# A change to a kernel

A Trainium2 kernel in Tile. Each change is traced through the code before it is run; then its result is given, and at the end why.

## The inputs

From the reference program:

~~~python
kernel_name = 'mk_gnn_ffn_d2_gnn_r16_6a7632'
~~~

The reference program's inputs, by name, type and shape:

~~~text
x: float32 [3125, 256]
src: int32 [50000]
dst: int32 [50000]
L0_gnn_W: float32 [256, 512]
L0_gnn_b: float32 [256]
L0_ffn_Wg: float32 [8, 256]
L0_ffn_bg: float32 [8]
L0_ffn_W1: float32 [8, 1024, 256]
L0_ffn_b1: float32 [8, 1024]
L0_ffn_W2: float32 [8, 256, 1024]
L0_ffn_b2: float32 [8, 256]
L1_gnn_W1: float32 [256, 256]
L1_gnn_W2: float32 [256, 256]
L1_gnn_b: float32 [256]
L1_ffn_router_w: float32 [8, 256]
L1_ffn_w1: float32 [8, 256, 256]
L1_ffn_b1: float32 [8, 256]
L1_ffn_w2: float32 [8, 256, 256]
L1_ffn_b2: float32 [8, 256]
~~~

## The kernel

This version passes the check below. Parts that the changes do not touch are left out, as marked.

~~~python
from contextlib import ExitStack
import concourse.bass as bass
import concourse.tile as tile
from concourse import mybir
from concourse.masks import make_identity
from concourse._compat import with_exitstack
F32 = mybir.dt.float32
F16 = mybir.dt.float16
BF16 = mybir.dt.bfloat16
I32 = mybir.dt.int32
AF = mybir.ActivationFunctionType
OP = mybir.AluOpType
AX = mybir.AxisListType
P = 128
D = 256
N = 3125
T = (N + P - 1) // P
LAST = N - (T - 1) * P
E = 50000
LA = 1
CD = (E + P - 1) // P
GE = 31
GP = GE + 1
NG = (CD + GE - 1) // GE
GC = 20
NK = (E + T * (P - 1)) // P
KC = 416
NE = 8
H = 1024
HC = H // P
# ... lines 31 to 49 stand in the diff
def groups(n, size, first=0):
    return [(a, min(a + size, n)) for a in range(first, n, size)]
def broadcast_rows(ap, n):
    return bass.AP(tensor=ap.tensor, offset=ap.offset, ap=[[0, P], [1, n]])
@with_exitstack
def gnn_ffn_kernel(ctx: ExitStack, tc: tile.TileContext, x, src_a, src_d, dst_d, dst_row,
# ... lines 56 to 58 left out
    PSUM = bass.MemoryType.PSUM
    const = ctx.enter_context(tc.tile_pool(name="const", bufs=1))
    keep = ctx.enter_context(tc.tile_pool(name="keep", bufs=1))
# ... lines 62 to 64 left out
    def bank(shape, dtype, tag, bufs=2):
        return psum.tile(shape, dtype, tag=tag, name=tag, bufs=bufs)
    X = keep.tile([P, T, D], F32)
# ... lines 68 to 74 left out
    nc.sync.dma_start(out=X[:LAST, T - 1, :], in_=x[(T - 1) * P:, :])
    ident = const.tile([P, P], F32)
    make_identity(nc, ident)
    eps = const.tile([P, 1], F32)
    nc.vector.memset(eps, EPS)
    iota_i = const.tile([P, KC], I32)
    nc.gpsimd.iota(iota_i, pattern=[[1, KC]], base=0, channel_multiplier=0)
    iota_f = const.tile([P, KC], F32)
    nc.vector.tensor_copy(iota_f, iota_i)
    iota_h = const.tile([P, KC], F16)
# ... lines 85 to 90 stand in the diff
                            pattern=[[1, NE], [-1, NE]], channel_multiplier=0)
    before = const.tile([P, NE, NE], BF16)
    nc.vector.tensor_copy(before, before_f)
    upper = const.tile([P, P], F32)
    nc.gpsimd.memset(upper, 1.0)
    nc.gpsimd.affine_select(out=upper, in_=upper, compare_op=OP.is_gt, fill=0.0, base=0,
                            pattern=[[1, P]], channel_multiplier=-1)
    upper_b = const.tile([P, P], BF16)
    nc.vector.tensor_copy(upper_b, upper)
    ones_f = const.tile([P, P], F32)
# ... lines 101 to 110 left out
    row2 = const.tile([P, 2], F32)
    nc.vector.tensor_copy(row2, rowi)
    real = const.tile([P, 1], F32)
# ... lines 114 to 123 left out
    fconst = of_first.enter_context(tc.tile_pool(name="fconst", bufs=1, side="right", reuse_waits="tile"))
# ... lines 125 to 145 left out
    with tc.tile_pool(name="edges", bufs=2) as ep:
# ... lines 147 to 156 left out
        qi = ep.tile([P, NG * GE], I32, bufs=1)
# ... lines 158 to 162 left out
        qb = ep.tile([P, NG, GP], BF16, bufs=1)
# ... lines 164 to 214 left out
        last = ep.tile([P, T], F32, bufs=1)
# ... lines 216 to 281 left out
    def top2(tp, n, score, score_exp, comb, best, sel):
        shape = [P, n, NE, NE]
        mine = score[:, :, :, None].to_broadcast(shape)
        other = score[:, :, None, :].to_broadcast(shape)
# ... lines 286 to 297 left out
        nc.vector.scalar_tensor_tensor(comb, rank, 1.5, score_exp, OP.is_lt, OP.mult)
# ... lines 299 to 301 left out
        nc.vector.tensor_reduce(total, comb, AX.X, OP.add)
        nc.vector.tensor_scalar(total, total, 1e-12, None, OP.max)
        nc.vector.reciprocal(total, total)
        nc.vector.tensor_mul(comb, comb, total[:, :, None].to_broadcast([P, n, NE]))
    class Routed:
# ... lines 307 to 312 stand in the diff
            pass
        return r
# ... lines 315 to 320 stand in the diff
        else:
            nc.vector.tensor_tensor(score, pl, bias[:, None, :].to_broadcast([P, n, NE]), OP.add)
        high = rp.tile([P, n], F32, name="high")
        nc.vector.tensor_reduce(high, score, AX.X, OP.max)
        ex = rp.tile([P, n, NE], F32, name="ex")
        nc.vector.tensor_tensor(ex, score, high[:, :, None].to_broadcast([P, n, NE]), OP.subtract)
        nc.scalar.activation(ex, ex, AF.Exp)
        comb = rp.tile([P, n, NE], F32, name="comb")
        best = rp.tile([P, n, NE], F32, name="best")
        sel = rp.tile([P, n, NE], F32, name="sel")
        if softmax_first:
            total = rp.tile([P, n], F32, name="total")
            nc.vector.tensor_reduce(total, ex, AX.X, OP.add)
            nc.vector.reciprocal(total, total)
            nc.vector.tensor_mul(ex, ex, total[:, :, None].to_broadcast([P, n, NE]))
            yield
            yield from top2(rp, n, ex, ex, comb, best, sel)
        else:
            yield
            yield from top2(rp, n, score, ex, comb, best, sel)
        if t1 == T:
            nc.vector.tensor_scalar(sel[:, n - 1, :], sel[:, n - 1, :], real, None, OP.mult)
# ... lines 343 to 350 stand in the diff
        yield
        yield
        count = rp.tile([P, NE * n], F32, name="count")
        nc.vector.tensor_copy(count, pp[:, 1].rearrange("p e t -> p (e t)"))
        upto = rp.tile([P, NE, n], F32, name="upto")
        flat = upto.rearrange("p e t -> p (e t)")
        nc.vector.tensor_tensor_scan(flat, ones_f[:, 0:1].to_broadcast([P, NE * n]), count, 0.0,
                                     OP.mult, OP.add)
        yield
        ends = upto[:, :, n - 1]
# ... lines 361 to 472 stand in the diff
        rows = ytab.shape[0]
        whole = rows // P
        zero = zeros[:, None, :].to_broadcast([P, whole, D])
        tc.keep_in_program_order(
            nc.sync.dma_start(out=ytab[:whole * P, :].rearrange("(p r) d -> p r d", p=P), in_=zero))
        if rows > whole * P:
            tc.keep_in_program_order(nc.sync.dma_start(out=ytab[whole * P:, :], in_=zeros[:rows - whole * P, :]))
    def score(sp, h, t0, t1, pl, Wt, xtab, also=None, kept=None, queue=nc.sync):
        first = HALVES[h][0]
        mv = norm_stats(lambda t: X[:, t, :], list(range(t0, t1)), "x")
# ... lines 483 to 487 left out
        for a, b in groups(t1 - t0, 2):
            pt = bank([P, 2, KD, P], F32, "tr")
# ... lines 490 to 494 left out
            for i in range(a, b):
                for k in range(KD):
                    nc.tensor.matmul(pl[:, t0 + i - first, :], hT[:, i - a, k, :], Wt[:, k, :],
                                     start=(k == 0), stop=(k == KD - 1))
        if kept is None:
            queue.dma_start(out=xtab[(t0 - first) * P:(t1 - first) * P, :].rearrange("(t p) d -> p t d", p=P),
                            in_=xn[:, :t1 - t0, :])
    def alone(dma, table, fresh=False):
        group = f"{table.name}{fresh}"
        tc.declare_no_dep(dma.ins, group=group, reason="other rows of the table")
# ... lines 505 to 617 stand in the diff
    def results(fp, h, r, ytab, t0, t1, over=False, bufs=2):
        first = HALVES[h][0]
        y2 = fp.tile([P, 2, 2, D], F32, name="y2", bufs=bufs)
        if not r.listed:
# ... lines 622 to 628 stand in the diff
        whole = min(t1, T - 1)
        if whole > t0:
            nc.sync.dma_start(out=y2[:, :whole - t0],
                              in_=ytab[2 * (t0 - first) * P:2 * (whole - first) * P, :]
                              .rearrange("(t p i) d -> p t i d", p=P, i=2))
        if t1 == T:
            nc.sync.dma_start(out=y2[:LAST, T - 1 - t0],
                              in_=ytab[2 * (T - 1 - first) * P:, :].rearrange("(p i) d -> p i d", i=2))
        return y2
# ... lines 638 to 643 left out
    def combine_all(fp, h, r, ytab, over, then=lambda t0, t1: None, bufs=2):
        for t0, t1 in groups(HALVES[h][1], 2, HALVES[h][0]):
            y2 = results(fp, h, r, ytab, t0, t1, over, bufs)
# ... lines 647 to 649 left out
    def store(t0, t1):
        whole = min(t1, T - 1)
# ... lines 652 to 660 left out
    qs = keep.tile([P, GW * P], BF16)
    cs = keep.tile([P, GW * P], BF16)
    def windows():
        with tc.tile_pool(name="windows", bufs=1, reuse_waits="tile") as wp:
# ... lines 665 to 706 left out
            of = wp.tile([P, GW, P], I32, name="w1")
# ... lines 708 to 711 left out
            low = wp.tile([P, GW, P], I32, name="w2")
# ... lines 713 to 730 left out
            for g0, g1 in groups(GW, 4):
                for dst, src in ((qs3, qf), (cs3, code)):
                    pt = bank([P, 4, P], F32, "tr")
# ... lines 734 to 737 left out
    def total_in(sp, into):
# ... lines 739 to 741 left out
        for _ in range(8):
            yield
        nc.vector.tensor_scalar(some_in, degin, 0.5, None, OP.is_gt)
        all_in = sp.tile([P, 1], F32, name="all_in")
        nc.vector.tensor_reduce(all_in, degin, AX.X, OP.add)
        yield
        yield
        pa = bank([1, 1], F32, "sb", 1)
        nc.tensor.matmul(pa, all_in, ones_f[:, 0:1], start=True, stop=True)
        yield
        nc.vector.tensor_scalar(missed, pa, -1.0, float(E), OP.mult, OP.add)
# ... lines 753 to 769 stand in the diff
            yield
        for i in range(2 * t0, 2 * t1):
            t = i // 2
            make(i + 1)
            hq, hc = hots.pop(i)
            if i % 2 == 0:
                at = hp.tile([P, T, P], BF16, name="at")
            g0 = i % 2 * n
# ... lines 778 to 784 stand in the diff
            if i % 2:
                nc.scalar.dma_start(out=atab[t], in_=at.rearrange("p i d -> p (i d)"))
    weights1 = (fW1, fb1, fW2, fb2)
    weights2 = (mw1, mb1, mw2, mb2)
    tabs1 = [tables(h, 1) for h in range(2)]
# ... lines 790 to 795 stand in the diff
                for t0, t1 in groups(b, 5, a):
                    first_layer(gp, t0, t1)
                    score(sp, h, t0, t1, pl[h], fWgt, tabs1[h][0])
                    if t0 < 10:
                        clear(tabs1[t0 // 5][1])
                if h == 0:
                    with tc.tile_pool(name="route", bufs=1, reuse_waits="tile") as rp:
                        routed1[0] = route(rp, 0, pl[0], fbgt, False, 1)
        def beside_first():
            yield from windows()
            with tc.tile_pool(name="route", bufs=1, reuse_waits="tile") as rp:
                yield from route_steps(routed1[1], rp, 1, pl[1], fbgt, False, 1)
# ... lines 808 to 814 stand in the diff
        kp = ctx.enter_context(tc.tile_pool(name="parts", bufs=1, side="right", reuse_waits="tile"))
        cp = ctx.enter_context(tc.tile_pool(name="comb1", bufs=2, side="right", reuse_waits="tile"))
        stats = kp.tile([P, T, 2], F32)
        parts = kp.tile([P, T, 3, D], BF16)
        def combine_and_split(h):
            for t0, t1 in groups(HALVES[h][1], 2, HALVES[h][0]):
                y2 = results(cp, h, routed1[h], tabs1[h][1], t0, t1)
                for _ in range(4):
# ... lines 823 to 839 left out
                    line = cp.tile([P, D], F32, name="line")
# ... lines 841 to 847 left out
                for t in range(t0, t1):
                    rest = cp.tile([P, D], F32, name="rest")
                    nc.vector.tensor_sub(rest, lines[t - t0], parts[:, t, 0, :])
                    nc.scalar.copy(parts[:, t, 1, :], rest)
                    rests.append(rest)
                yield
                yield
# ... lines 855 to 867 stand in the diff
        unfit_i = keep.tile([1, 1], I32)
        nc.vector.tensor_copy(unfit_i, unfit)
    def dense(gp, t, s, feat, some, emb, sq):
        both = gp.tile([P, 2, D], F32, name="both", bufs=2)
        nc.vector.scalar_tensor_tensor(both[:, 0, :], s, deg[:, t:t + 1], feat, OP.mult, OP.add)
        nc.vector.scalar_tensor_tensor(both[:, 1, :], s, deg[:, t:t + 1], feat, OP.mult, OP.mult)
        pt = bank([P, 2 * KD, P], F32, "tr")
        for k in range(2 * KD):
            nc.tensor.transpose(pt[:, k, :], both[:, k // KD, (k % KD) * P:(k % KD + 1) * P], ident)
        hT = gp.tile([P, 2 * KD, P], F32, name="hT4", bufs=2)
        nc.scalar.copy(hT, pt)
        po = bank([P, D], F32, "y")
        for k in range(2 * KD):
            nc.tensor.matmul(po, hT[:, k, :], (hW1t if k < KD else hW2t)[:, k % KD, :],
# ... lines 882 to 888 stand in the diff
        nc.scalar.activation(sq[:, :n], sq[:, :n], AF.Sqrt)
        nc.vector.tensor_scalar(sq[:, :n], sq[:, :n], 1e-12, None, OP.max)
        nc.vector.reciprocal(sq[:, :n], sq[:, :n])
        for t in range(t0, t1):
            nc.vector.scalar_tensor_tensor(X[:, t, :], emb[:, t - t0, :], sq[:, t - t0, :],
                                           X[:, t, :], OP.mult, OP.add)
    def plus_normed(t, xn):
        nc.gpsimd.tensor_add(X[:, t, :], X[:, t, :], xn)
    def to_the_end():
        tabs2 = [tables(h, 2, bool(h)) for h in range(2)]
        routed2 = [Routed(False), Routed()]
        with tc.tile_pool(name="ahead", bufs=6, side="right", reuse_waits="tile") as ap, \
                tc.tile_pool(name="prod", bufs=1, reuse_waits="tile") as gp:
            at = {}
            def load(t):
                if t % 8 < 6:
                    at[t] = ap.tile([P, T, P], BF16, name="at")
                else:
                    at[t] = gp.tile([P, T, P], BF16, name="at2", bufs=2)
                nc.sync.dma_start(out=at[t].rearrange("p i d -> p (i d)"), in_=atab[t])
# ... lines 909 to 915 left out
            def finish_tile(sp, t, s):
# ... lines 917 to 924 left out
                if t == t1 - 1:
# ... lines 926 to 931 left out
                    if h == 0 and t1 == HALVES[0][1]:
                        r = routed2[0]
                        with tc.tile_pool(name="route2", bufs=1, reuse_waits="tile") as rp:
# ... lines 935 to 945 left out
            with tc.tile_pool(name="score2", bufs=1, reuse_waits="tile") as sp:
                pairs = groups(T, 2)
                for n, batch in enumerate([pairs[:4]] + [[p] for p in pairs[4:]]):
# ... lines 949 to 961 left out
                    for (i0, i1), some in turns:
                        for i in range(i0, i1):
                            for a, b in some:
                                for t in range(a, b):
                                    for k in range(3):
                                        nc.tensor.matmul(sums[a][:, t - a, :], at[t][:, i, :],
# ... lines 968 to 970 left out
                        for t in range(a, b):
                            finish_tile(sp, t, sums[a][:, t - a, :])
        with tc.tile_pool(name="ffn2", bufs=3, side="right", reuse_waits="tile") as fp:
            def beside_third():
# ... lines 975 to 981 stand in the diff
                    for _ in range(3):
                        yield
                    for t in range(t0, t1):
# ... lines 985 to 1012 stand in the diff
            local = op.tile([P, KC], F32)
            dtile = op.tile([1, KC], I32)
            with tc.tile_pool(name="sort", bufs=1) as sp:
                def work(tag, dtype, n=CD):
                    return sp.tile([P, KC], dtype, tag=tag, name=tag)[:, :n]
                def sort_steps():
                    di = di_all
                    si = si_all
                    ti = work("i2", I32)
# ... lines 1022 to 1057 left out
                    ptile = bank([1, KC], F32, "tr")
# ... lines 1059 to 1117 left out
            with tc.tile_pool(name="gnn2", bufs=1) as gp:
# ... lines 1119 to 1124 left out
                        line = gp.tile([P, D + 1], F32, name="line", bufs=2)
# ... lines 1126 to 1132 left out
                for k0, k1 in groups(NK, GK):
                    _, at = nc.values_load_multi_w_load_instructions(
                        dtile[0:1, k0:k1], engines=[mybir.EngineType.DVE], min_val=0, max_val=T - 1,
                        skip_runtime_bounds_check_because="a count of tiles, held to T - 1")
                    for k in range(k0, k1):
                        g = gp.tile([P, D + 1], F32, bufs=12)
                        nc.gpsimd.indirect_dma_start(
                            out=g, out_offset=None, in_=table,
                            in_offset=bass.IndirectOffsetOnAxis(ap=idx[:, k:k + 1], axis=0))
# ... lines 1142 to 1147 left out
                for t0, t1 in groups(T, 5):
                    emb = gp.tile([P, 5, D], F32, name="emb", bufs=2)
                    sq = gp.tile([P, 5, 1], F32, name="sq", bufs=2)
                    some = gp.tile([P, 5, 1], F32, name="some", bufs=2)
                    nc.vector.tensor_scalar(some[:, :t1 - t0], acc[:, t0:t1, D:], 0.5, None, OP.is_gt)
                    for t in range(t0, t1):
                        i = t - t0
                        dense(gp, t, acc[:, t, :D], feat[:, t, :], some[:, i, :], emb[:, i, :], sq[:, i, :])
                    unit(emb, sq, t0, t1)
        tabs2 = [tables(h, 2) for h in range(2)]
        routed2 = []
        for h, (a, b) in enumerate(HALVES):
            with tc.tile_pool(name="score2", bufs=2, reuse_waits="tile") as sp, tc.tile_pool(name="route2", bufs=1, reuse_waits="tile") as rp:
                pl = bank([P, b - a, NE], F32, "sb", 1)
# ... lines 1162 to 1173 stand in the diff
    with fits_all.Else():
        to_the_end_by_edges()
def _layout(i):
    import numpy as np
    def lanes(a, n):
# ... lines 1179 to 1203 left out
def kernel(**inputs):
# ... lines 1205 to 1209 left out
    for name, a in _layout({k: np.asarray(v) for k, v in inputs.items()}).items():
        a = np.ascontiguousarray(a)
        arrays[f"in_{name}"] = a
        args.append(nc.dram_tensor(f"in_{name}", a.shape, mybir.dt.from_np(a.dtype), kind="ExternalInput").ap())
    args.append(nc.dram_tensor("out", [N, D], F32, kind="ExternalOutput").ap())
# ... lines 1215 to 1218 left out
~~~

## The check

Each version is built for the chip and then run in the instruction-level simulator with its race detector on. The run must end, and the outputs must be finite and agree with the reference within bounds. A version can fail by a data race, a semaphore race, a deadlock, NaN or inf, wrong values, a read of memory that it has not written, or a refusal by the build. The simulator fills memory that was never written with NaN and refuses most reads of bytes that still belong to an earlier tile. Tile gives a tile its slot at its first write; tiles of one tag take their slots in the order in which the code first writes them, while other ready work may be reordered; a deadlock over slots is found when the kernel is built.

## Change 1, to the kernel above

~~~diff
--- before.py
+++ after.py
@@ -31,19 +31,23 @@
 KD = D // P
 EPS = 1e-5
 assert NK <= KC
-S = 256
-SH = S // P
-HALVES = ((0, 13), (13, T))
-SETS = 16
-ALL = 20
-NL = ALL * SH
+HALVES = ((0, 14), (14, T))
+UNITS = (4, 3)
+FIXED = [NE * u for u in UNITS]
+SX = 2
+XS = 10
 def tokens(h):
     t0, t1 = HALVES[h]
     return min(t1 * P, N) - t0 * P
-assert all((2 * tokens(h) + NE * (S - 1)) // S <= ALL for h in range(2))
+def extra(h):
+    each = tokens(h) - UNITS[h] * P
+    return max(min(-(-each // (SX * P)) * m, (2 * tokens(h) - m * (UNITS[h] * P - SX * P + 1)) // (SX * P))
+               for m in range(1, NE + 1))
+assert max(extra(h) for h in range(2)) <= XS
 W = 4
 GT = P // W
 GW = (T * GT + P - 1) // P
+SG = GT // 2
 B = 32
 NB = (E - P) // B + 2
 BL = (E + B - 1) // B
@@ -85,6 +89,8 @@
     nc.vector.tensor_copy(iota_h, iota_i)
     iota_b = const.tile([P, P], BF16)
     nc.vector.tensor_copy(iota_b, iota_i[:, :P])
+    spread_g = const.tile([P, P, SG], BF16)
+    nc.vector.tensor_copy(spread_g, iota_i[:, :P, None].to_broadcast([P, P, SG]))
     before_f = const.tile([P, NE, NE], F32)
     nc.gpsimd.memset(before_f, 1.0)
     nc.gpsimd.affine_select(out=before_f, in_=before_f, compare_op=OP.is_gt, fill=0.0, base=0,
@@ -307,6 +313,11 @@
         def __init__(self, listed=True):
             self.listed = listed
             self.done = False
+            self.lists = {}
+        def column(self, c):
+            for (a, b), lists in self.lists.items():
+                if a <= c < b:
+                    return [x[:, c - a:c - a + 1] for x in lists]
     def route(*args, listed=True):
         r = Routed(listed)
         for _ in route_steps(r, *args):
@@ -315,6 +326,7 @@
     def route_steps(r, rp, h, pl, bias, softmax_first, layer):
         t0, t1 = HALVES[h]
         n = t1 - t0
+        room = float(UNITS[h] * P)
         score = rp.tile([P, n, NE], F32, name="score")
         if bias is None:
             nc.vector.tensor_copy(score, pl)
@@ -343,8 +355,8 @@
             nc.vector.tensor_scalar(best[:, n - 1, :], best[:, n - 1, :], real, None, OP.mult)
         selb = rp.tile([P, NE, n], BF16, name="selb")
         nc.vector.tensor_copy(selb, sel.rearrange("p t e -> p e t"))
-        for _ in range(3):
-            yield
+        yield
+        yield
         pp = bank([P, 2, NE, n], F32, "sa", 1)
         nc.tensor.matmul(pp[:, 0], upper_b, selb, start=True, stop=True)
         nc.tensor.matmul(pp[:, 1], all_b, selb, start=True, stop=True)
@@ -361,112 +373,131 @@
         many = rp.tile([P, NE], F32, name="many")
         nc.vector.tensor_copy(many[:, 0:1], ends[:, 0:1])
         nc.vector.tensor_sub(many[:, 1:], ends[:, 1:], ends[:, :NE - 1])
-        yield
-        manyi = rp.tile([P, NE], I32, name="manyi")
-        nc.vector.tensor_scalar(manyi, many, float(S - 1), None, OP.add)
-        nc.vector.tensor_scalar(manyi, manyi, S.bit_length() - 1, None, OP.arith_shift_right)
-        sets = rp.tile([P, NE], F32, name="sets")
-        nc.vector.tensor_copy(sets, manyi)
-        yield
-        last = rp.tile([P, NE], F32, name="last")
-        nc.vector.tensor_tensor_scan(last, ones_f[:, :NE], sets, 0.0, OP.mult, OP.add)
-        r.over = keep.tile([1, 1], F32, tag=f"over{layer}{h}", name="over")
-        nc.vector.tensor_scalar(r.over, last[0:1, NE - 1:], -float(SETS), 0.0, OP.add, OP.max)
-        yield
         shift = rp.tile([P, NE], F32, name="shift")
-        nc.vector.tensor_sub(shift, last, sets)
-        nc.vector.tensor_scalar(shift, shift, float(S), None, OP.mult)
+        nc.vector.tensor_scalar(shift, iota_f[:, :NE], room, None, OP.mult)
+        stop = rp.tile([P, NE], F32, name="stop")
+        nc.vector.tensor_scalar(stop, shift, room - 0.5, None, OP.add)
         nc.vector.tensor_sub(shift[:, 1:], shift[:, 1:], ends[:, :NE - 1])
         yield
+        extrai = rp.tile([P, NE], I32, name="extrai")
+        nc.vector.tensor_scalar(extrai, many, -room, 0.0, OP.add, OP.max)
+        nc.vector.tensor_scalar(extrai, extrai, SX * P - 1, None, OP.add)
+        nc.vector.tensor_scalar(extrai, extrai, (SX * P).bit_length() - 1, None, OP.arith_shift_right)
+        extras = rp.tile([P, NE], F32, name="extras")
+        nc.vector.tensor_copy(extras, extrai)
+        r.last = keep.tile([P, NE], F32, tag=f"last{layer}{h}", name="last")
+        nc.vector.tensor_tensor_scan(r.last, ones_f[:, :NE], extras, 0.0, OP.mult, OP.add)
+        r.over = r.last[0:1, NE - 1:]
+        yield
+        away = rp.tile([P, NE], F32, name="away")
+        nc.vector.tensor_sub(away, r.last, extras)
+        nc.vector.tensor_scalar(away, away, float(SX * P), FIXED[h] * P - 0.5, OP.mult, OP.add)
+        nc.vector.tensor_sub(away, away, stop)
         place = rp.tile([P, NE, n], F32, name="place")
         nc.vector.tensor_sub(place.rearrange("p e t -> p (e t)"), flat, count)
         nc.vector.tensor_add(place, place, pp[:, 0])
+        yield
         nc.vector.tensor_add(place, place, shift[:, :, None].to_broadcast([P, NE, n]))
-        yield
-        past = rp.tile([1, ALL, NE], F32, name="past")
-        nc.vector.tensor_tensor(past, iota_f[0:1, :ALL, None].to_broadcast([1, ALL, NE]),
-                                last[0:1, None, :].to_broadcast([1, ALL, NE]), OP.is_ge)
-        who = rp.tile([1, ALL], F32, name="who")
-        nc.vector.tensor_reduce(who, past, AX.X, OP.add)
-        r.expert = keep.tile([1, ALL], I32, tag=f"expert{layer}{h}", name="expert")
-        nc.vector.tensor_scalar(r.expert, who, float(NE - 1), None, OP.min)
-        yield
+        past = rp.tile([P, NE, n], F32, name="past")
+        nc.vector.tensor_tensor(past, place, stop[:, :, None].to_broadcast([P, NE, n]), OP.is_gt)
+        nc.vector.tensor_mul(past, past, away[:, :, None].to_broadcast([P, NE, n]))
+        nc.vector.tensor_add(place, place, past)
         one = [best, rp.tile([P, n, NE], F32, name="second")]
         nc.vector.tensor_sub(one[1], sel, best)
-        at = rp.tile([P, 2, n], F32, name="at")
-        r.weight = keep.tile([P, 2, n], F32, tag=f"weight{layer}{h}", name="weight")
+        r.at = keep.tile([P, 2, n], F32, tag=f"at{layer}{h}", name="at")
         for i in range(2):
             yield
             got = rp.tile([P, n, NE], F32, name="got")
             nc.vector.tensor_mul(got, one[i], place.rearrange("p e t -> p t e"))
-            nc.vector.tensor_reduce(at[:, i, :], got, AX.X, OP.add)
-            got = rp.tile([P, n, NE], F32, name="got")
-            nc.vector.tensor_mul(got, one[i], comb)
-            nc.vector.tensor_reduce(r.weight[:, i, :], got, AX.X, OP.add)
-        yield
-        r.weight_x = keep.tile([P, 2, n], F32, tag=f"weightx{layer}{h}", name="weight_x")
-        nc.vector.scalar_tensor_tensor(r.weight_x, at, float(SETS * S) - 0.5, r.weight, OP.is_gt, OP.mult)
+            nc.vector.tensor_reduce(r.at[:, i, :], got, AX.X, OP.add)
+        yield
+        def weights():
+            r.weight = keep.tile([P, 2, n], F32, tag=f"weight{layer}{h}", name="weight")
+            for i in range(2):
+                got = rp.tile([P, n, NE], F32, name="got")
+                nc.vector.tensor_mul(got, one[i], comb)
+                nc.vector.tensor_reduce(r.weight[:, i, :], got, AX.X, OP.add)
+                yield
+            r.weight_x = keep.tile([P, 2, n], F32, tag=f"weightx{layer}{h}", name="weight_x")
+            nc.vector.scalar_tensor_tensor(r.weight_x, r.at, FIXED[h] * P - 0.5, r.weight, OP.is_gt, OP.mult)
         if not r.listed:
-            nc.vector.tensor_sub(r.weight, r.weight, r.weight_x)
             assert t1 < T
             r.place = keep.tile([P, 2, n], I32, tag=f"place{layer}{h}", name="place")
             r.place_y = keep.tile([P, 2, n], I32, tag=f"placey{layer}{h}", name="place_y")
-            nc.vector.tensor_copy(r.place, at)
-            nc.vector.tensor_scalar(r.place_y, at, float(SETS * S - 1), None, OP.min)
+            nc.vector.tensor_copy(r.place, r.at)
+            nc.vector.tensor_scalar(r.place_y, r.at, float(FIXED[h] * P - 1), None, OP.min)
+            yield from weights()
+            nc.vector.tensor_sub(r.weight, r.weight, r.weight_x)
             r.done = True
             return
         if t1 == T:
-            away = rp.tile([P, 1], F32, name="away")
-            nc.vector.tensor_scalar(away, real, -float(NL * P), float(NL * P), OP.mult, OP.add)
-            nc.vector.tensor_scalar(at[:, :, n - 1], at[:, :, n - 1], away, None, OP.add)
+            none = rp.tile([P, 1], F32, name="none")
+            nc.vector.tensor_scalar(none, real, -float(1 << 15), float(1 << 15), OP.mult, OP.add)
+            nc.vector.tensor_scalar(r.at[:, :, n - 1], r.at[:, :, n - 1], none, None, OP.add)
+        yield from list_steps(r, rp, h, layer, 0, FIXED[h])
+        yield from weights()
+        r.done = True
+        yield
+    def list_steps(r, rp, h, layer, c0, c1):
+        t0, t1 = HALVES[h]
+        n = t1 - t0
+        nl = c1 - c0
         ati = rp.tile([P, 2, n], I32, name="ati")
-        nc.vector.tensor_copy(ati, at)
+        nc.vector.tensor_copy(ati, r.at)
         qi = rp.tile([P, 2, n], I32, name="qi")
         nc.vector.tensor_scalar(qi, ati, P - 1, None, OP.bitwise_and)
         qb = rp.tile([P, 2, n], BF16, name="qb")
         nc.vector.tensor_copy(qb, qi)
         nc.vector.tensor_scalar(qi, ati, 7, None, OP.arith_shift_right)
         cb = rp.tile([P, 2, n], BF16, name="cb")
-        nc.vector.tensor_copy(cb, qi)
+        nc.vector.tensor_scalar(cb, qi, -float(c0), None, OP.add)
         cols = []
         for i in range(2):
             yield
-            lane = rp.tile([P, n, P], BF16, name=f"lane{i}")
-            for a, b in groups(n, 7):
-                nc.vector.tensor_tensor(lane[:, a:b], qb[:, i, a:b, None].to_broadcast([P, b - a, P]),
-                                        iota_b[:, None, :].to_broadcast([P, b - a, P]), OP.is_equal)
-                yield
-            col = rp.tile([P, n, 2, NL], BF16, name=f"col{i}")
-            nc.vector.tensor_tensor(col[:, :, 1, :], cb[:, i, :, None].to_broadcast([P, n, NL]),
-                                    iota_b[:, None, :NL].to_broadcast([P, n, NL]), OP.is_equal)
-            nc.vector.tensor_tensor(col[:, :, 0, :], col[:, :, 1, :],
-                                    iota_b[:, 1:n + 1, None].to_broadcast([P, n, NL]), OP.mult)
-            nc.vector.tensor_scalar(col[:, :, 1, :], col[:, :, 1, :], row2[:, i:i + 1], None, OP.mult)
+            lane = rp.tile([P, P, n], BF16, name=f"lane{i}")
+            nc.vector.tensor_tensor(lane, qb[:, i, None, :].to_broadcast([P, P, n]), spread_g[:, :, :n], OP.is_equal)
+            yield
+            col = rp.tile([P, 2, nl, n], BF16, name=f"col{i}")
+            nc.vector.tensor_tensor(col[:, 1], cb[:, i, None, :].to_broadcast([P, nl, n]), spread_g[:, :nl, :n],
+                                    OP.is_equal)
+            nc.vector.tensor_tensor(col[:, 0], col[:, 1],
+                                    iota_b[:, None, 1:n + 1].to_broadcast([P, nl, n]), OP.mult)
+            nc.vector.tensor_scalar(col[:, 1], col[:, 1], row2[:, i:i + 1], None, OP.mult)
             cols.append((lane, col))
-        for _ in range(3):
-            yield
-        pt = bank([P, 2, NL], F32, "sa", 1)
+        for _ in range(2):
+            yield
+        pt = bank([P, 2, nl], F32, "sa", 1)
         for i, (lane, col) in enumerate(cols):
             for t in range(n):
-                nc.tensor.matmul(pt, lane[:, t, :], col[:, t], start=(i + t == 0), stop=(i + t == n))
-            yield
-        yield
-        low = rp.tile([P, NL], F32, name="low")
+                nc.tensor.matmul(pt, lane[:, :, t], col[:, :, :, t], start=(i + t == 0), stop=(i + t == n))
+            yield
+        yield
+        low = rp.tile([P, nl], F32, name="low")
         nc.vector.tensor_scalar(low, pt[:, 1, :], -float(2 * P), None, OP.add)
-        which = rp.tile([P, NL], F32, name="which")
+        which = rp.tile([P, nl], F32, name="which")
         nc.vector.scalar_tensor_tensor(which, pt[:, 0, :], float(2 * P), low, OP.mult, OP.add)
-        r.put = keep.tile([P, NL], I32, tag=f"put{layer}{h}", name="put")
-        r.take = keep.tile([P, NL], I32, tag=f"take{layer}{h}", name="take")
-        whole = rp.tile([P, NL], I32, name="whole")
+        put = keep.tile([P, nl], I32, tag=f"put{layer}{h}{c0}", name="put")
+        take = keep.tile([P, nl], I32, tag=f"take{layer}{h}{c0}", name="take")
+        whole = rp.tile([P, nl], I32, name="whole")
         nc.vector.tensor_scalar(whole, which, 0.0, None, OP.max)
-        nc.vector.tensor_scalar(r.take, whole, 1, None, OP.arith_shift_right)
-        none = rp.tile([P, NL], F32, name="none")
+        nc.vector.tensor_scalar(take, whole, 1, None, OP.arith_shift_right)
+        none = rp.tile([P, nl], F32, name="no")
         nc.vector.tensor_scalar(none, pt[:, 0, :], 0.5, float(1 << 20), OP.is_lt, OP.mult)
-        nc.vector.tensor_tensor(r.put, which, none, OP.max)
-        r.done = True
-        yield
+        nc.vector.tensor_tensor(put, which, none, OP.max)
+        r.lists[c0, c1] = (take, put)
+    def extra_sets(rp, h, r, layer):
+        past = rp.tile([1, XS, NE], F32, name="xpast")
+        nc.vector.tensor_tensor(past, iota_f[0:1, :XS, None].to_broadcast([1, XS, NE]),
+                                r.last[0:1, None, :].to_broadcast([1, XS, NE]), OP.is_ge)
+        who = rp.tile([1, XS], F32, name="who")
+        nc.vector.tensor_reduce(who, past, AX.X, OP.add)
+        r.expert = keep.tile([1, XS], I32, tag=f"expert{layer}{h}", name="expert")
+        nc.vector.tensor_scalar(r.expert, who, float(NE - 1), None, OP.min)
+        if r.listed:
+            for _ in list_steps(r, rp, h, layer, FIXED[h], FIXED[h] + XS * SX):
+                pass
     def tables(h, layer, listed=True):
-        rows = ((HALVES[h][1] - HALVES[h][0]) * P, 2 * tokens(h)) if listed else (ALL * S, ALL * S)
+        rows = ((HALVES[h][1] - HALVES[h][0]) * P, 2 * tokens(h)) if listed else ((FIXED[h] + XS * SX) * P,) * 2
         return (dram.tile([rows[0], D], F32, name=f"xtab{layer}{h}{int(listed)}"),
                 dram.tile([rows[1], D], F32, name=f"ytab{layer}{h}{int(listed)}"))
     def clear(ytab):
@@ -505,113 +536,139 @@
         tc.add_to_no_dep_group(group, dma.ins)
     ENGINES = {mybir.EngineType.PE, mybir.EngineType.DVE, mybir.EngineType.Activation,
                mybir.EngineType.Pool, mybir.EngineType.SP}
-    def experts(fp, sets, routed, tabs, weights, nh, act, ahead, beside=(), fresh=False, early=0):
+    def fixed(h):
+        return [(h, e, None) for e in range(NE)]
+    def extras_of(h):
+        return [(h, None, x) for x in range(XS)]
+    def load_weights(fp, weights, nh, e, got, part):
         W1, b1, W2, b2 = weights
+        if part == 0:
+            w1 = fp.tile([P, KD, nh * P], F32, name="w1")
+            nc.sync.dma_start(out=w1, in_=W1[e].rearrange("e (k p) h -> p (e k) h", p=P))
+            bt = fp.tile([P, 1, nh], F32, name="bt", bufs=3)
+            nc.sync.dma_start(out=bt, in_=b1[:, e, :])
+            got += [w1, bt]
+        else:
+            w2 = fp.tile([P, nh, D], F32, name="w2")
+            nc.sync.dma_start(out=w2, in_=W2[e].rearrange("e (c p) d -> p (e c) d", p=P))
+            b2t = fp.tile([P, D], F32, name="b2t", bufs=3)
+            nc.sync.dma_start(out=b2t, in_=b2[e, :].to_broadcast([P, D]))
+            got += [w2, b2t]
+    def experts(fp, sets, routed, tabs, weights, nh, act, beside=(), fresh=False, early=0, loaded=None,
+                now=None, room=8):
         lead = 2 if nh > 2 else 3
         beside = list(beside)
-        who, loaded, taken, turned = {}, {}, {}, {}
+        loaded = {} if loaded is None else loaded
+        who, turned = {}, {}
+        taken = {}
+        at = [0, 0]
+        todo = []
+        for k, (h, e, x) in enumerate(sets):
+            first, n = (UNITS[h] * e, UNITS[h]) if x is None else (FIXED[h] + SX * x, SX)
+            todo += [(k, first + j, j, n) for j in range(n)]
+        def units(k):
+            h, e, x = sets[k]
+            return (UNITS[h] * e, UNITS[h]) if x is None else (FIXED[h] + SX * x, SX)
         def slot():
             for b in beside:
                 next(b, None)
         def expert(k):
-            h, s = sets[k]
-            if (h, s) not in who:
-                mine = [i for g, i in sets if g == h]
+            h, e, x = sets[k]
+            if x is None:
+                return slice(e, e + 1)
+            if (h, x) not in who:
+                mine = [i for g, _, i in sets if g == h and i is not None]
                 _, regs = nc.values_load_multi_w_load_instructions(
                     routed[h].expert[0:1, mine[0]:mine[-1] + 1], engines=[mybir.EngineType.SP],
                     min_val=0, max_val=NE - 1,
                     skip_runtime_bounds_check_because="a count of experts, held to NE - 1")
                 who.update({(h, i): v for i, v in zip(mine, regs)})
-            return bass.ds(who[h, s], 1)
-        def load1(k):
-            if k < len(sets):
-                e = expert(k)
-                w1 = fp.tile([P, KD, nh * P], F32, name="w1")
-                nc.sync.dma_start(out=w1, in_=W1[e].rearrange("e (k p) h -> p (e k) h", p=P))
-                bt = fp.tile([P, 1, nh], F32, name="bt", bufs=3)
-                nc.sync.dma_start(out=bt, in_=b1[:, e, :])
-                loaded[k] = [w1, bt]
-        def load2(k):
-            if k < len(sets):
-                e = expert(k)
-                w2 = fp.tile([P, nh, D], F32, name="w2")
-                nc.sync.dma_start(out=w2, in_=W2[e].rearrange("e (c p) d -> p (e c) d", p=P))
-                b2t = fp.tile([P, D], F32, name="b2t", bufs=3)
-                nc.sync.dma_start(out=b2t, in_=b2[e, :].to_broadcast([P, D]))
-                loaded[k] += [w2, b2t]
-        def take(upto, most):
-            while len(taken) < len(sets) and most:
-                k = len(taken)
-                if k >= (upto if routed[sets[k][0]].listed else upto - ahead + 3):
-                    return
-                h, s = sets[k]
+            return bass.ds(who[h, x], 1)
+        def load(k, part):
+            if k < len(sets) and len(loaded.setdefault(k, [])) == 2 * part:
+                load_weights(fp, weights, nh, expert(k), loaded[k], part)
+        def take(most):
+            while most and at[0] < len(todo):
+                k, c, j, n = todo[at[0]]
+                h = sets[k][0]
                 if not routed[h].done:
                     return
                 if not routed[h].listed:
-                    g = fp.tile([P, SH, D], F32, name="rows", bufs=4)
-                    nc.sync.dma_start(out=g, in_=tabs[h][0][s * S:(s + 1) * S, :].rearrange("(j p) d -> p j d", p=P))
-                    taken[k] = [g[:, j, :] for j in range(SH)]
-                    most -= 1
+                    if at[0] + n > at[1] + 3 * max(UNITS):
+                        return
+                    g = fp.tile([P, max(UNITS), D], F32, name="rows", bufs=4)
+                    nc.sync.dma_start(out=g[:, :n], in_=tabs[h][0][c * P:(c + n) * P, :].rearrange("(j p) d -> p j d", p=P))
+                    taken[k] = [g[:, i, :] for i in range(n)]
+                    at[0] += n
                     continue
-                taken[k] = []
-                for j in range(SH):
-                    c = s * SH + j
-                    g = fp.tile([P, D], F32, name="g", bufs=SH * ahead)
-                    nc.gpsimd.indirect_dma_start(
-                        out=g, out_offset=None, in_=tabs[h][0],
-                        in_offset=bass.IndirectOffsetOnAxis(ap=routed[h].take[:, c:c + 1], axis=0))
-                    taken[k].append(g)
+                if at[0] >= at[1] + room:
+                    return
+                g = fp.tile([P, D], F32, name="g", bufs=room)
+                nc.gpsimd.indirect_dma_start(
+                    out=g, out_offset=None, in_=tabs[h][0],
+                    in_offset=bass.IndirectOffsetOnAxis(ap=routed[h].column(c)[0], axis=0))
+                taken.setdefault(k, []).append(g)
+                at[0] += 1
                 most -= 1
         def turn(k):
             if k < len(sets):
-                px = bank([P, KD, S], F32, "tr")
-                for j in range(SH):
-                    for i in range(KD):
-                        nc.tensor.transpose(px[:, i, j * P:(j + 1) * P], taken[k][j][:, i * P:(i + 1) * P], ident)
-                turned[k] = fp.tile([P, KD, S], F32, name="xs", bufs=2)
-                nc.vector.tensor_copy(turned[k], px)
+                n = units(k)[1]
+                turned[k] = fp.tile([P, KD, max(UNITS) * P], F32, name="xs", bufs=1)
+                for i in range(KD):
+                    px = bank([P, max(UNITS), P], F32, "tr")
+                    for j in range(n):
+                        nc.tensor.transpose(px[:, j, :], taken[k][j][:, i * P:(i + 1) * P], ident)
+                    nc.vector.tensor_copy(turned[k][:, i, :n * P], px[:, :n].rearrange("p j l -> p (j l)"))
+                at[1] += n
         with tc.manual_schedule(engines=ENGINES):
             for _ in range(early):
                 slot()
-            take(1 + ahead, 1)
+            take(units(0)[1])
             for k in range(lead):
-                load1(k)
-                load2(k)
-            take(1 + ahead, ahead)
+                load(k, 0)
+                load(k, 1)
+            take(room)
             turn(0)
-            for k, (h, s) in enumerate(sets):
+            for k, (h, e, x) in enumerate(sets):
+                if now is not None:
+                    now[0] = k
+                c0, n = units(k)
                 w1, bt, w2, b2t = loaded[k]
-                hid = fp.tile([P, nh, S], F32, name="hid", bufs=2)
+                hid = fp.tile([P, nh, max(UNITS) * P], F32, name="hid", bufs=2 if nh == 2 else 1)
                 for c in range(nh):
-                    ph = bank([P, 2, S], F32, "big")
+                    ph = bank([P, max(UNITS) * P], F32, "big")
                     for i in range(KD):
-                        nc.tensor.matmul(ph[:, 0, :], w1[:, i, c * P:(c + 1) * P], turned[k][:, i, :],
+                        nc.tensor.matmul(ph[:, :n * P], w1[:, i, c * P:(c + 1) * P], turned[k][:, i, :n * P],
                                          start=(i == 0), stop=(i == KD - 1))
-                    nc.scalar.activation(hid[:, c, :], ph[:, 0, :], act, bias=bt[:, 0, c:c + 1])
+                        if i == 0 or nh == 2:
+                            slot()
+                    nc.scalar.activation(hid[:, c, :n * P], ph[:, :n * P], act, bias=bt[:, 0, c:c + 1])
                     slot()
-                load1(k + lead)
+                load(k + lead, 0)
                 turn(k + 1)
-                take(k + 2 + ahead, 3)
+                take(1)
                 slot()
-                ys = fp.tile([P, SH, D], F32, name="ys", bufs=3)
-                for j in range(SH):
+                if not routed[h].listed:
+                    ys = fp.tile([P, max(UNITS), D], F32, name="ys", bufs=2)
+                for j in range(n):
                     py = bank([P, D], F32, "y")
                     for c in range(nh):
                         nc.tensor.matmul(py, hid[:, c, j * P:(j + 1) * P], w2[:, c, :],
                                          start=(c == 0), stop=(c == nh - 1))
-                        if c == nh // 2 and nh > 2:
+                        if c % 2 and c < nh - 1:
                             slot()
-                    nc.vector.tensor_add(ys[:, j, :], py, b2t)
+                    y = fp.tile([P, D], F32, name="y", bufs=4) if routed[h].listed else ys[:, j, :]
+                    nc.vector.tensor_add(y, py, b2t)
                     if routed[h].listed:
-                        c = s * SH + j
                         alone(nc.gpsimd.indirect_dma_start(
-                            out=tabs[h][1], out_offset=bass.IndirectOffsetOnAxis(ap=routed[h].put[:, c:c + 1], axis=0),
-                            in_=ys[:, j, :], in_offset=None, bounds_check=2 * tokens(h) - 1, oob_is_err=False),
+                            out=tabs[h][1], out_offset=bass.IndirectOffsetOnAxis(ap=routed[h].column(c0 + j)[1], axis=0),
+                            in_=y, in_offset=None, bounds_check=2 * tokens(h) - 1, oob_is_err=False),
                             tabs[h][1], fresh)
+                    take(1)
                     slot()
-                load2(k + lead)
+                load(k + lead, 1)
                 if not routed[h].listed:
-                    nc.sync.dma_start(out=tabs[h][1][s * S:(s + 1) * S, :].rearrange("(j p) d -> p j d", p=P), in_=ys)
+                    nc.sync.dma_start(out=tabs[h][1][c0 * P:(c0 + n) * P, :].rearrange("(j p) d -> p j d", p=P), in_=ys[:, :n])
             for b in beside:
                 for _ in b:
                     pass
@@ -622,7 +679,7 @@
             for t in range(t0, t1):
                 for i in range(2):
                     nc.gpsimd.indirect_dma_start(
-                        out=y2[:, t - t0, i, :], out_offset=None, in_=ytab if over else ytab[:SETS * S, :],
+                        out=y2[:, t - t0, i, :], out_offset=None, in_=ytab if over else ytab[:FIXED[h] * P, :],
                         in_offset=bass.IndirectOffsetOnAxis(
                             ap=(r.place if over else r.place_y)[:, i, t - first:t - first + 1], axis=0))
             return y2
@@ -753,17 +810,15 @@
         yield
     def count_edges(hp, t0, t1):
         C = W * T
-        n = GT // 2
+        n = SG
         hots = {}
         def make(i):
             if i < 2 * t1:
                 mine = slice(i * n, (i + 1) * n)
-                hq = hp.tile([P, n, P], BF16, name="hq")
-                nc.vector.tensor_tensor(hq, qs[:, mine, None].to_broadcast([P, n, P]),
-                                        iota_b[:, None, :].to_broadcast([P, n, P]), OP.is_equal)
-                hc = hp.tile([P, n, C], BF16, name="hc")
-                nc.vector.tensor_tensor(hc, cs[:, mine, None].to_broadcast([P, n, C]),
-                                        iota_b[:, None, :C].to_broadcast([P, n, C]), OP.is_equal)
+                hq = hp.tile([P, P, n], BF16, name="hq")
+                nc.vector.tensor_tensor(hq, qs[:, None, mine].to_broadcast([P, P, n]), spread_g, OP.is_equal)
+                hc = hp.tile([P, C, n], BF16, name="hc")
+                nc.vector.tensor_tensor(hc, cs[:, None, mine].to_broadcast([P, C, n]), spread_g[:, :C, :], OP.is_equal)
                 hots[i] = hq, hc
         make(2 * t0)
         for _ in range(4):
@@ -778,7 +833,7 @@
             for g in range(0, n, 4):
                 pa = bank([P, 4, T, W], F32, "sb" if g % 8 else "sa", 1)
                 for j in range(4):
-                    nc.tensor.matmul(pa[:, j], hq[:, g + j, :], hc[:, g + j, :], start=True, stop=True)
+                    nc.tensor.matmul(pa[:, j], hq[:, :, g + j], hc[:, :, g + j], start=True, stop=True)
                 nc.scalar.copy(at[:, :, W * (g0 + g):W * (g0 + g + 4)].rearrange("p i (g w) -> p i g w", w=W),
                                pa.rearrange("p g i w -> p i g w"))
                 yield
@@ -790,6 +845,10 @@
     routed1 = [None, Routed()]
     into = keep.tile([P, GW, W], F32)
     with tc.tile_pool(name="ffn", bufs=2, reuse_waits="tile") as fp:
+        loaded1 = {k: [] for k in range(2)}
+        for k in range(2):
+            for part in range(2):
+                load_weights(fp, weights1, HC, slice(k, k + 1), loaded1[k], part)
         with tc.tile_pool(name="gnn", bufs=2, reuse_waits="tile") as gp, tc.tile_pool(name="score", bufs=2, reuse_waits="tile") as sp:
             pl = [bank([P, b - a, NE], F32, ("sa", "sb")[h], 1) for h, (a, b) in enumerate(HALVES)]
             for h, (a, b) in enumerate(HALVES):
@@ -808,7 +867,7 @@
             with tc.tile_pool(name="onehots", bufs=2, reuse_waits="tile") as hp:
                 yield from total_in(hp, into)
                 yield from count_edges(hp, 0, T)
-            for _ in range((SETS + 1) * 13 - steps[0]):
+            while now[0] <= NE:
                 yield
             yield from combine_and_split(0)
         of_first.close()
@@ -855,13 +914,9 @@
                 for t in range(t0, t1):
                     nc.gpsimd.tensor_sub(parts[:, t, 2, :], rests[t - t0], parts[:, t, 1, :])
                 yield
-        steps = [0]
-        def counted(work):
-            for _ in work:
-                steps[0] += 1
-                yield
-        experts(fp, [(h, s) for h in range(2) for s in range(SETS)], routed1, tabs1, weights1, HC, AF.Relu, 4,
-                [counted(beside_first())])
+        now = [0]
+        experts(fp, fixed(0) + fixed(1), routed1, tabs1, weights1, HC, AF.Relu, [beside_first()],
+                loaded=loaded1, now=now)
         unfit = keep.tile([1, 1], F32)
         nc.vector.tensor_add(unfit, routed1[0].over, routed1[1].over)
         nc.vector.tensor_add(unfit, unfit, missed)
@@ -882,7 +937,7 @@
                              start=(k == 0), stop=(k == 2 * KD - 1))
         nc.vector.scalar_tensor_tensor(emb, po, some, hbt, OP.mult, OP.add)
         nc.vector.scalar_tensor_tensor(emb, emb, 0.01, emb, OP.mult, OP.max)
-        junk = gp.tile([P, D], F32, name="junk", bufs=2)
+        junk = gp.tile([P, D], F32, name="junk", bufs=1)
         nc.scalar.activation(junk, emb, AF.Square, accum_out=sq)
     def unit(emb, sq, t0, t1):
         n = t1 - t0
@@ -975,7 +1030,7 @@
                 with tc.tile_pool(name="route3", bufs=1, reuse_waits="tile") as rp:
                     yield from route_steps(routed2[1], rp, 1, state["pl"], None, True, 2)
             def beside_fourth():
-                for _ in range((SETS + 1) * 5 + 3):
+                while now2[0] <= NE:
                     yield
                 for t0, t1 in groups(HALVES[0][1], 2):
                     y2 = results(cp, 0, routed2[0], tabs2[0][1], t0, t1)
@@ -985,28 +1040,31 @@
                         combine(0, routed2[0].weight, y2, t0, t)
                         yield
                     store(t0, t1)
-            experts(fp, [(h, s) for h in range(2) for s in range(SETS)], routed2, tabs2, weights2, KD, AF.Gelu,
-                    8, [beside_third(), beside_fourth()], early=3)
+            now2 = [0]
+            experts(fp, fixed(0) + fixed(1), routed2, tabs2, weights2, KD, AF.Gelu,
+                    [beside_third(), beside_fourth()], early=3, now=now2, room=12)
             with tc.tile_pool(name="last", bufs=1, reuse_waits="tile") as lp:
                 combine_all(lp, 1, routed2[1], tabs2[1][1], False, store, 6)
             over = small.tile([1, 1], F32, name="over2")
             nc.vector.tensor_add(over, routed2[0].over, routed2[1].over)
             over_i = small.tile([1, 1], I32, name="over_i")
             nc.vector.tensor_copy(over_i, over)
-        more = nc.values_load(over_i[0:1, 0:1], min_val=0, max_val=2 * (ALL - SETS),
-                              skip_runtime_bounds_check_because="sets over SETS, of two halves")
+        more = nc.values_load(over_i[0:1, 0:1], min_val=0, max_val=2 * XS,
+                              skip_runtime_bounds_check_because="extra sets of two halves")
         with tc.If(more > 0):
             with tc.tile_pool(name="ffn2", bufs=3, reuse_waits="tile") as fp:
                 for h in range(2):
-                    experts(fp, [(h, s) for s in range(SETS, ALL)], routed2, tabs2, weights2, KD, AF.Gelu, 4,
-                            fresh=True)
+                    with tc.tile_pool(name="route4", bufs=1, reuse_waits="tile") as rp:
+                        extra_sets(rp, h, routed2[h], 2)
+                    experts(fp, extras_of(h), routed2, tabs2, weights2, KD, AF.Gelu, fresh=True)
                     combine_all(fp, h, routed2[h], tabs2[h][1], True, store)
     def to_the_end_by_edges():
         with tc.tile_pool(name="ffn", bufs=2, reuse_waits="tile") as fp:
             combine_all(cp, 1, routed1[1], tabs1[1][1], False)
             for h in range(2):
-                experts(fp, [(h, s) for s in range(SETS, ALL)], routed1, tabs1, weights1, HC, AF.Relu, 4,
-                        fresh=True)
+                with tc.tile_pool(name="route4", bufs=1, reuse_waits="tile") as rp:
+                    extra_sets(rp, h, routed1[h], 1)
+                experts(fp, extras_of(h), routed1, tabs1, weights1, HC, AF.Relu, fresh=True)
                 combine_all(cp, h, routed1[h], tabs1[h][1], True)
         with tc.tile_pool(name="sorted", bufs=1) as op:
             idx = op.tile([P, KC], I32)
@@ -1162,12 +1220,13 @@
                 for t0, t1 in groups(b, 5, a):
                     score(sp, h, t0, t1, pl, rWt, tabs2[h][0], plus_normed)
                 routed2.append(route(rp, h, pl, None, True, 2))
+                extra_sets(rp, h, routed2[h], 2)
         with tc.tile_pool(name="ffn2", bufs=3, reuse_waits="tile") as fp:
             for h in range(2):
                 clear(tabs2[h][1])
-                experts(fp, [(h, s) for s in range(ALL)], routed2, tabs2, weights2, KD, AF.Gelu, 4)
+                experts(fp, fixed(h) + extras_of(h), routed2, tabs2, weights2, KD, AF.Gelu)
                 combine_all(cp, h, routed2[h], tabs2[h][1], False, store)
-    other = nc.values_load(unfit_i[0:1, 0:1], min_val=0, max_val=E + 2 * (ALL - SETS),
+    other = nc.values_load(unfit_i[0:1, 0:1], min_val=0, max_val=E + 2 * XS,
                            skip_runtime_bounds_check_because="edges and sets that do not fit")
     with tc.If(other == 0) as fits_all:
         to_the_end()
~~~

### Trace

1. Hunks in order.
- Constants: `HALVES = ((0,14),(14,25))`, `UNITS = (4,3)`, `FIXED = [32,24]`, `SX = 2`, `XS = 10`, `SG = 16`.
- New const tile `spread_g` [P,128,16] bf16.
- `Routed.lists` and `column`.
- `route_steps`: `room`, fixed places per expert, extras, `r.last`, `r.at`, deferred `weights()`.
- `list_steps`: `lane` [P,P,n], `col` [P,2,nl,n], PSUM tag `sa`, `take`/`put`.
- `extra_sets`; `tables` rows.
- `experts`: per-unit `take`, tags `g`, `rows`, `xs` (bufs 1), `hid`, `y`, `ys`; PSUM `tr`, `big`, `y`.
- `results` slice `FIXED[h]*P`.
- `count_edges`: transposed one-hots.
- Weight preload `loaded1`; waits on `now`; `junk` bufs 1; overflow paths.

2. Constants. tokens(0) = 1792, tokens(1) = 3125 − 1792 = 1333. Does the assert hold? h=0: each = 1280, ceiling 5; the second term is (3584 − 257m)//256; m=2 gives min(10,11) = 10, m=3 gives min(15,10) = 10, m=4 gives 9. h=1: each = 949, ceiling 4; (2666 − 129m)//256; m=2 gives 8, m=3 gives 8. The maximum 10 equals `XS`, so the assert holds.

3. `spread_g[p,q,g] = q`, copied from `iota_i` before any use. Slices: `[:, :, :n]` with n = 14 or 11 ≤ 16; `[:, :nl, :n]` with nl = 32, 24 or 20; `[:, :C, :]` with C = 100 ≤ 128. In `count_edges`, `hq[p,q,g] = (qs[p,g] == q)`, so `hq[:, :, g+j]` is the old `hq[:, g+j, :]` with step 16. Values are unchanged.

4. Places. `flat − count + pp[:,0] + shift` gives e·room plus the rank within expert e. `stop` = e·room + room − 0.5, read from `shift` before the subtraction of `ends`. `away` = start·256 + FIXED·128 − 0.5 − stop = start·256 + FIXED·128 − (e+1)·room, an integer. Rank = room lands on FIXED·128 + start·256, the first row of the extra set. `extrai` takes an integral value, adds 255 and shifts by 8. `r.over` is the number of extra sets, a view of a `keep` tile that lives to the end.

5. Lists. For pad lanes `at` = 32768, so the column is 256 and `cb` = 256 − c0, which is 256 or 232; neither is below nl. Real columns stay under 52, exact in bf16. `pt` is 2·32·4 = 256 bytes in one bank. `start` is set only at i = t = 0, and later matmuls write the same columns. `stop=(i + t == n)` holds only at i=1, t=n−1. The operand `col[:, :, :, t]` keeps partitions in dim 0 and steps n elements later, 14 or 11, an element step inside the row.

6. Is `routed[1].done` true in time for `turn(8)`, which indexes `taken[8][j]`? It runs at k=7. Layer 1: each set calls `slot()` 16 + 1 + 4·4 = 33 times, so about 247 slots precede it, against 27 yields of the route plus those of `windows()`, whose body is left out. Once done, `take(1)` calls continue: `at[1]` = 28 after `turn(6)` at k=5, and the `take(1)` calls there fetch units 32 to 35. Set 8 needs 32 to 34.

7. Pace of `take`, layer 1, room 8. Opening: `take(4)`, then `take(8)` stops at `at[0]` = 8. `turn(0)` sets `at[1]` = 4. At k=0, `turn(1)` has units 4 to 7 and sets 8; five calls fetch 8 to 11 (limit 16 allows unit 12 as well). At k=1, `turn(2)` finds 8 to 11. In half 1 each set needs 3 and gets 4 calls. Tag `g` has 8 slots: unit u is written only when u − 8 < `at[1]`, whose transposes were already issued.

8. Layer 2, half 0 unlisted. `rows` loads whole sets while `at[0] + 4 ≤ at[1] + 12`: sets 0 to 2 at the start, set 3 after `turn(1)`; never more than three unturned of four slots. `most` is not decremented there, and the bound ends the loop. Set 7 is taken after `turn(5)`. Listed units start when 32 < `at[1]` + 12, after `turn(5)` at k=4, about 13 slots a set into the run; the route of half 1 needs 27 yields with `early=3`. Are unwritten xtab rows read? The fill of the unlisted table is in lines 909 to 945, left out; the shape comes from `tables`, 52·128 rows, and c + n ≤ 52.

9. `xs` with one slot. `turn(k+1)` is issued after all first-layer matmuls of set k, the only readers of `turned[k]`. The DVE copy waits on them, and they depend on nothing later. Each `px` is 4·128·4 = 2048 bytes, one bank; `ph` is 512 fp32, one bank. With n = 3 or 2 only `[:n]` parts are written and read. `hid` with one slot: activation for set k+1 follows the second-layer matmuls of set k, which precede set k+1's matmuls on PE; the Trainium skill, "PSUM — Partial Sum Buffer", states that matmuls complete in program order.

10. Weights. The preload fills both slots of `w1`, `w2` and two of three of `bt`, `b2t`. `load(0,·)` and `load(1,·)` see length 4 and skip. `load(2,0)` is issued after set 0's readers of `w1`, and `load(2,1)` after those of `w2`. Each `experts` call without `loaded` gets a fresh dict.

11. `while now[0] <= NE`. The wait ends at k=9, after every scatter of half 0 (k ≤ 7) was issued. `now` reaches 15, so the final drain cannot spin. `now` and `now2` are bound before the generators first run.

12. Tag reuse. `got` is one slot, each tile read before the next is written. In the unlisted route `weights()` runs before the subtraction of `weight_x`. The tag `take{layer}{h}{c0}` differs for c0 = 0 and FIXED. In the last path layer-2 tags repeat those of `to_the_end` with the same shapes for half 1; the branches are exclusive.

13. Overflow. Mean load is 448 of 512 and 333 of 384, so extras are more likely than before. Overflowed rows match no fixed column and keep cleared zeros. The second pass scatters them and combines with `over=True`. `extra_sets` writes `r.expert` before `expert(k)` loads it; ten registers are fewer than the sixteen for each half in the former main call. `column(c)` finds (32,52) for c = 32 to 51. Unused extra slots get `put` = 2^20, dropped by `bounds_check`, and `take` = 0.

14. Space, per partition. `ffn`: `hid` 16 KiB ×1 equals 8 ×2, `xs` 4 KiB equals before, `y` 4 against 6, `g` 8 unchanged. `spread_g` adds 4 KiB. `ffn2` grows: `rows` 8→16, `hid` 4→8, `ys` + `y` 6→12, `g` 16→12. The preload now places 64 KiB of weights while `gnn` and `score` are live. The total depends on pools in left-out lines and cannot be formed.

15. Weighing. No printed line yields a certain fault. The riskiest new access is the gather into `g` and its use in `turn`, closed by `if at[0] >= at[1] + room: return` and the counts of step 7. SBUF space and the unlisted table fill remain open on unprinted lines. The forecast is a pass, with a refusal for space as the next most likely outcome.

Verdict before the run: it passes the check (chance of passing: 62 in 100).

### Result

The version deadlocked.

~~~text
DeadlockException: Deadlock detected!
Tile rows_10403 (needed by I-10404, InstDMACopy from kernel.py::600) is waiting for a slot of tag 'rows' (without tag= or offset=, a tile's tag is its name) of pool 'ffn2' (bufs=4); all of that tag's slots are held by rows_10395, rows_10397, rows_10399, rows_10401.
Tile g_11097 (needed by I-11100, InstDMACopy from kernel.py::607) is waiting for a slot of tag 'g' (without tag= or offset=, a tile's tag is its name) of pool 'ffn2' (bufs=8); all of that tag's slots are held by g_10989, g_10993, g_11042, g_11046, g_11050, g_11054, g_11058, g_11062.
If the tiles on a line above must be live at the same time, raise bufs= for their tag or give some of them another tag.
  line 1274, in kernel: with tile.TileContext(nc) as tc:
~~~

## Trying a fix

`rows_10403` finds all four `rows` slots of `ffn2` held. Tag `g` with `bufs=8` means the default `room`, and `rows` is made only for an unlisted half, so this is `experts(fp, extras_of(h), ...)` under `more > 0`, not the main call with `room=12`. Half 0 is unlisted, and its extra sets have n = `SX` = 2. The new line `if at[0] + n > at[1] + 3 * max(UNITS)` allows 12 units ahead, which is six such sets. `g_11097` belongs to half 1; its unit 0 is turned on PE behind half 0's stuck work, so it follows from the first. The bound should count sets, as `rows` slots do. More slots would spend SBUF. The `g` limit already equals its slots.

~~~diff
--- before.py
+++ after.py
@@ -595,5 +595,5 @@
                     return
                 if not routed[h].listed:
-                    if at[0] + n > at[1] + 3 * max(UNITS):
+                    if at[0] + n > at[1] + 3 * n:
                         return
                     g = fp.tile([P, max(UNITS), D], F32, name="rows", bufs=4)
~~~

For extra sets the limit becomes 6 units, three of four `rows` slots unturned; a fifth tile is loaded only after `turn(0)` and `turn(1)` are issued. For the fixed sets of half 0, n is 4, so the main call is unchanged. Set k+1 is still loaded before its turn, and no tile grows. Half 1's `g` tiles then drain in program order. What remains is a fault that the deadlock hid: wrong values, a race, or an unwritten row of the unlisted table, whose fill is left out. Chance of passing: 80 in 100.

The patched version passed the check.

The pass confirms that the build can order the loads and that the `g` wait went with the `rows` wait; the patched version was not run on a chip. It does not show whether the run entered `tc.If(more > 0)`. The patch cures the fault. It gives up only a read-ahead of six extra sets that four slots could not hold; fixed sets keep theirs.

## Why change 1 failed

The rule that decides the case comes from the code and the message: in the fixed order of `manual_schedule`, a write that waits for a slot holds up everything written after it on its engine, so the reader that frees the slot must not depend on that work; here `turn(1)` depends, through set 0's matmuls, on weights loaded on SP behind the waiting `rows` load. Tag `rows` spends one slot per set, whatever the set holds. Before the change every set had `SH` units, and `upto - ahead + 3` counted sets, which admitted four at the opening and left at most three unturned after each turn.

On a chip. The build stops while the instructions are being ordered, so no program exists and nothing reaches a chip.

The trace in hindsight. Step 8 went wrong: "never more than three unturned of four slots". It wrote the bound as `at[0] + 4 ≤ at[1] + 12`, taking n = 4 for every unlisted call. Step 13 visited the overflow path but checked only lists and registers, never `rows`. The printed code showed it: `todo` gives n = `SX` for extra sets, and `routed2 = [Routed(False), Routed()]` leaves half 0 unlisted.

Other slips:
- Step 8: sets 3 and 4 are both taken after `turn(1)`; set 7 follows `turn(4)`, where `at[1]` = 20, not `turn(5)`; a set of four units calls `slot()` 6 + 1 + 4 = 11 times, not 13.
- Step 7: the five calls at k=0 fetch units 8 to 12, not 8 to 11.
- Step 13: in the unlisted half the overflowed rows do not rest on cleared zeros; `place_y` is held to the last fixed row and `weight_x` is taken out of `weight`. The second pass stores that half's sets with a plain DMA, not a scatter.
- Step 14: the preload places 32 KiB of weights per partition, not 64; `w1` and `w2` are 8 KiB each, and there are two of each.
- Step 15: "No printed line yields a certain fault" is false, since the printed bound on `rows` does. The SBUF space it feared was no fault; the patched version has the same tiles.

To carry over. When a look-ahead bound is counted in units but a tag spends one slot per set, work the bound out at every call site with its own set size, the smallest and those inside `tc.If` branches included, and compare with `bufs` the number of tiles written before the oldest one's last reader, at the opening and after each turn.
